# A change to a kernel

A Trainium2 kernel in raw Bass. Each change is traced through the code before it is run; then its result is given, and at the end why.

## The inputs

From the reference program:

~~~python
kernel_name = 'mk_adaln_d1_jaxref_r8_2598e1'
~~~

The reference program's inputs, by name, type and shape:

~~~text
L0_attn_x: float32 [16, 256, 256]
L0_attn_w0: float32 [2, 128, 128]
L0_attn_w1: float32 [2, 128, 128]
L0_attn_w2: float32 [2, 128, 128]
L0_attn_W_qkv: float32 [256, 768]
L0_attn_W_lr: float32 [256, 6]
L0_attn_b_lr: float32 [6]
L0_attn_W_proj: float32 [256, 256]
L0_attn_onorm_w: float32 [128]
L0_ffn_gate_w: float32 [64, 256]
L0_ffn_w_gate: float32 [64, 176, 256]
L0_ffn_w_up: float32 [64, 176, 256]
L0_ffn_w_down: float32 [64, 256, 176]
L0_ffn_sh_gate: float32 [352, 256]
L0_ffn_sh_up: float32 [352, 256]
L0_ffn_sh_down: float32 [256, 352]
L0_c: float32 [16, 256]
L0_wmod: float32 [256, 1536]
~~~

## The kernel

This version passes the check below. Parts that the changes do not touch are left out, as marked.

~~~python
from contextlib import ExitStack
import numpy as np
import concourse.bass as bass
from concourse import mybir
F32 = mybir.dt.float32
BF16 = mybir.dt.bfloat16
I32 = mybir.dt.int32
ACT = mybir.ActivationFunctionType
ALU = mybir.AluOpType
AX_X = mybir.AxisListType.X
P = 128
B, L, D = 16, 256, 256
H, HD = 2, 128
KD = D // P
N = B * L
UPB = L // P
NLR = 3 * H
CH = 64
NC = L // CH
BG = 4
NG = B // BG
E, TOPK = 64, 6
F, FS = 176, 352
CAP = 2 * ((N * TOPK + E - 1) // E)
CT = CAP // P
TT = N // P
# ... lines 27 to 32 stand in the diff
FIRST = 4
LATE = 2
ROW = D + 8
ZR = CT // 2
ROWS_KEPT = 10
# ... lines 38 to 48 left out
class PhaseSems:
    def __init__(self, nc):
        self.nc, self.taken = nc, []
    def __enter__(self):
        return self
# ... lines 54 to 59 stand in the diff
            self.nc.all_engine_barrier(sem_only=True)
class Sig:
    def __init__(self, sems, name, per, step=1, ahead=False):
        self.sem = sems.take(name)
        self.per, self.step, self.off = per, step, per if ahead else 0
# ... lines 65 to 83 left out
def make_identity(nc, pool, ident, done, value=1.0):
    pool.memset(ident, 0.0).then_inc(done, 1)
    pool.wait_ge(done, 1)
    pool.affine_select(out=ident, in_=ident, compare_op=ALU.not_equal, fill=value, base=0,
                       pattern=[[-1, P]], channel_multiplier=1).then_inc(done, 1)
def phase_qkv(nc, T, first, firstT, wproj, onorm, wgate):
    NX, NY = 5, 3
    NQ = 3 * D + NLR
    with ExitStack() as ctx:
        sems = ctx.enter_context(PhaseSems(nc))
        def sb(name, shape, dt=F32):
            return ctx.enter_context(nc.sbuf_tensor("q_" + name, shape, dt))
        def ps(name, shape, dt=F32):
            return ctx.enter_context(nc.psum_tensor("q_" + name, shape, dt))
        ident = sb("ident", [P, P])
# ... lines 99 to 117 left out
        low = sb("low", [P, TT, NLR])
        lr = sb("lr", [P, TT, NLR])
        tT = sb("tT", [P, 2, 3 * H, UPB, P])
        half = sb("half", [P, UPB, 4])
# ... lines 122 to 125 left out
        wload, id_done, consts, c_in, m_in, n_in, c_silu, m_made, m_kept, n_made, n_kept, n_out = (sems.take("q_" + n) for n in (
            "wload", "ident", "consts", "c_in", "m_in", "n_in", "c_silu", "m_made", "m_kept", "n_made", "n_kept", "n_out"))
        neg_d, exp_d, ln_d, lr_d, lr_out, first_in = (sems.take("q_" + n) for n in ("neg", "exp", "ln", "lr", "lr_out", "first_in"))
        x_in = [sems.take(f"q_x_in{i}") for i in range(NX)]
        kv_out = [sems.take(f"q_kv_out{i}") for i in range(NY)]
        t_out = [sems.take(f"q_t_out{i}") for i in range(2)]
        stat_d, aggr_d, var_d, root_d, xn_d = (sems.take("q_" + n) for n in ("stat", "aggr", "var", "root", "xn"))
        turned_h, kept_h, made_q, silu_d, zl_d = (sems.take("q_" + n) for n in ("th", "kh", "mq", "silu", "zl"))
        sq_d, sum_d, norm_d, eps_d, inv_d, scaled, turned_y, kept_y = (sems.take("q_" + n) for n in (
# ... lines 135 to 141 left out
        def _(sp):
# ... lines 143 to 146 left out
            def store_kv(b):
                sp.wait_ge(scaled, (b + 1) * UPB)
                rows = slice(b * L, (b + 1) * L)
# ... lines 150 to 155 left out
            def load_first(n):
                dst, key = (first, "") if n < 6 else (firstT, "T")
                w, b2 = n % 6 // 2, n % 2
                sp.dma_start(dst[:, w, 2 * b2:2 * b2 + 2, :], T[("w0", "w2", "w1")[w] + key].rearrange("h p n -> p h n")).then_inc(first_in, 16)
# ... lines 160 to 172 left out
            for s in steps:
# ... lines 174 to 185 left out
                if s == 11:
                    sp.dma_start(wproj[:, :, :], T["wproj"].rearrange("(k p) n -> p k n", p=P)).then_inc(first_in, 16)
                    sp.dma_start(onorm[:, :], T["onorm"].rearrange("(p a) -> p a", a=1)).then_inc(first_in, 16)
                    sp.dma_start(wgate[:, :, :], T["gateT"].rearrange("(k p) n -> p k n", p=P)).then_inc(first_in, 16)
# ... lines 190 to 200 left out
        def _(pool):
            make_identity(nc, pool, ident[:, :], id_done)
            pool.memset(half[:, :, :], 0.5).then_inc(consts, 1)
            pool.memset(mhalf[:, :], -0.5).then_inc(consts, 1)
            pool.wait_ge(consts, 2)
            for s in steps:
                if real(s - 2):
                    pool.wait_ge(sum_d, (s - 1) * UPB)
                    pool.tensor_tensor(nrm[:, :, :], ssum[:, :, :], half[:, :, :], ALU.pow).then_inc(norm_d, 1)
# ... lines 210 to 317 left out
        def _(v):
# ... lines 319 to 357 left out
                def step(ins):
                    ins.then_inc(n_kept, 1)
                    done[0] += 1
                    v.wait_ge(n_kept, done[0])
# ... lines 362 to 397 left out
            v.scalar_tensor_tensor(out=lr[:, :, :], in0=zl[:, :, :], scalar=0.0, in1=low[:, :, :],
                                   op0=ALU.max, op1=ALU.add).then_inc(lr_d, 1)
# ... lines 400 to 452 left out
def phase_fast_weights(nc, T, z, key, keys, mask, run, identf, ones, low, rows, dest, first, firstT, wproj, onorm, wgate):
# ... lines 454 to 457 left out
    LOTS, Q = 3, 4
    W0, W2, W1 = range(LOTS)
    M = LOTS * Q
    ITS = NG * NC
    RR = ROWS_KEPT
# ... lines 463 to 465 left out
    with ExitStack() as ctx:
        sems = ctx.enter_context(PhaseSems(nc))
        def sb(name, shape, dt=F32):
            return ctx.enter_context(nc.sbuf_tensor("f_" + name, shape, dt))
        def sig(name, per, step=1):
            return [Sig(sems, f"f_{name}{x}", per, step) for x in range(2)]
# ... lines 472 to 477 left out
        half = sb("half", [P, M])
# ... lines 479 to 517 left out
        consts, initn, firstsq, cleared, carrier = (sems.take("f_" + n) for n in (
# ... lines 519 to 538 left out
        filled, cleared_y, w_scaled, tables = (sems.take("f_side_" + n) for n in (
            "filled", "cleared_y", "w_scaled", "tables"))
        x_in = [sems.take(f"f_x_in{i}") for i in range(4)]
# ... lines 542 to 548 stand in the diff
            "oeps", "xeps", "x1", "norm", "rows", "pick", "place"))
        X1, NORM, ROWS, PICK, PLACE = 2, 2, 2, 6, 5
        block = ctx.enter_context(nc.Block(no_gpsimd_drain=True))
        qkvT = T["qkvT"].rearrange("j d (g x s c t) -> x j d g s c t", g=NG, x=2, s=2, c=NC)
        kvv = T["kv"].rearrange("(g x s c t) n -> x s g c t n", g=NG, x=2, s=2, c=NC)
        lrv = T["lr"].rearrange("(h t) (g x s u) n -> x s g u h t n", t=CH, g=NG, x=2, s=2)
# ... lines 555 to 557 left out
        CLEARS = N * TOPK // (P * ZR)
# ... lines 559 to 576 left out
        def _(sp):
            def load_kv(x, it):
# ... lines 579 to 584 left out
                if it or x:
                    for s2 in range(2):
                        rows = slice(CH * s2, CH * s2 + CH)
                        sp.dma_start(kv[rows, x, :], kvv[x, s2, g, c, :, :]).then_inc(k_in[x].sem, 16)
                        sp.dma_start(lr[rows, x, :], lrv[x, s2, g, c // 2, c % 2, :, :]).then_inc(k_in[x].sem, 16)
# ... lines 590 to 595 left out
            def load_x(i):
# ... lines 597 to 599 left out
                for s2 in range(2):
                    sp.dma_start(xin[CH * s2:CH * s2 + CH, i % 4, :], xv[i % 2, s2, g, c, :, :]).then_inc(x_in[i % 4], 16)
            def load_mod(x, g):
                if g >= 1:
                    sp.wait_ge(rows_d, ROWS * (g * 2 * NC + x - 1))
                for s2 in range(2):
                    sp.dma_start(md[CH * s2:CH * s2 + CH, x, :, :].rearrange("p j n -> p (j n)"),
                                 mv[x, s2, g:g + 1, 0:3, :].rearrange("a j n -> a (j n)").broadcast_to([CH, 3 * D])).then_inc(md_in[x], 16)
            def store_x1(i):
                sp.wait_ge(x1_d, X1 * (i + 1))
                sp.dma_start(T["xh"][i // 2, :, i % 2, 0, :], x1[:, i % 4, :]).then_inc(x1_out[i % 4], 16)
            def store_h(i):
                sp.wait_ge(kept_x, i + 1)
                sp.dma_start(T["xh"][i // 2, :, i % 2, 1, :], h2T[:, i % 4, :, :].rearrange("p k t -> p (k t)")).then_inc(h_out[i % 4], 16)
            def fill(e):
# ... lines 615 to 647 left out
        def _(pe):
            freed = [None, None]
            def spare_bank(b, sem, value):
                if freed[b] is not None:
                    pe.wait_ge(*freed[b])
                freed[b] = (sem, value)
# ... lines 654 to 677 left out
            def grad(x, m, b2, h):
                rows, cols = slice(CH * b2, CH * b2 + CH), slice(h * HD, (h + 1) * HD)
# ... lines 680 to 931 left out
        def _(v):
# ... lines 933 to 1034 left out
            def gate_x(x, it, b):
# ... lines 1036 to 1046 left out
                v.tensor_tensor(x1[:, i % 4, :], pg[:, :], xin[:, i % 4, :], ALU.add).then_inc(x1_d, 1)
# ... lines 1048 to 1055 left out
            def rows_x(x, it):
# ... lines 1057 to 1063 left out
                if i >= RR:
                    v.wait_ge(rows_out[i % RR // 2], 16 * TOPK * 2 * (i // RR))
                    v.wait_ge(turned_x, i - RR + 1)
                v.scalar_tensor_tensor(out=rows[:, i % RR, 0:D], in0=hm[:, :], scalar=roots[:, x, 2:3], in1=md[:, x, 1, :],
                                       op0=ALU.mult, op1=ALU.add).then_inc(rows_d, 1)
            def pick(x, it):
# ... lines 1070 to 1077 left out
                v.tensor_scalar(near[:, x, 0:TOPK], top[:, x, 0:TOPK], top[:, x, 0:1], LEAST, ALU.subtract, ALU.max).then_inc(pick_d, 1)
# ... lines 1079 to 1085 left out
                v.tensor_scalar(mask[:, i, :], marked[:, x, 0:E], 1.5, None, ALU.is_gt).then_inc(pick_d, 1)
                v.wait_ge(pick_d, PICK * (i + 1) - 1)
                v.wait_ge(pick_d, PICK * (i))
                v.tensor_tensor(run[:, i + 1, :], run[:, i, :], mask[:, i, :], ALU.add).then_inc(pick_d, 1)
            def place(x, it):
                i = tile_of(x, it)
                v.wait_ge(kept_l, i + 2)
                v.scalar_tensor_tensor(out=key[:, i, :], in0=lz[:, (i + 1) % 2, E:2 * E], scalar=float(KEEP), in1=ebase[:, :],
                                       op0=ALU.min, op1=ALU.add).then_inc(place_d, 1)
                v.wait_ge(place_d, PLACE * (i + 1) - 4)
                v.tensor_tensor(key[:, i, :], key[:, i, :], mask[:, i, :], ALU.mult).then_inc(place_d, 1)
                v.wait_ge(place_d, PLACE * (i + 1) - 3)
                v.max(keys[:, i, :], key[:, i, :]).then_inc(place_d, 1)
                v.wait_ge(place_d, PLACE * (i + 1) - 2)
                v.tensor_scalar(dest[:, i, :], keys[:, i, :], -1.0, None, ALU.add).then_inc(place_d, 1)
                if i == 0:
                    v.wait_ge(w_scaled, KD + 1)
                v.tensor_tensor(rows[:, i % RR, D:ROW], keys[:, i, :], code[:, i, :], ALU.add).then_inc(place_d, 1)
# ... lines 1104 to 1110 left out
        def _(pool):
            pool.memset(blank[:, :, :], 0.0).then_inc(tables, 1)
            pool.memset(half[:, :], 0.5).then_inc(consts, 1)
            for n, (dst, value) in enumerate(((identb, 1.0), (identf, 1.0), (beta_i, BETA), (gamma_l, GAMMA_L))):
                pool.memset(dst[:, :], 0.0).then_inc(cleared, 1)
                pool.wait_ge(cleared, n + 1)
                pool.affine_select(out=dst[:, :], in_=dst[:, :], compare_op=ALU.not_equal, fill=value, base=0,
                                   pattern=[[-1, P]], channel_multiplier=1).then_inc(consts, 1)
            pool.memset(gamma_r[:, :, :], 0.0).then_inc(cleared, 1)
            pool.wait_ge(cleared, 5)
            pool.affine_select(out=gamma_r[:, :, :], in_=gamma_r[:, :, :], compare_op=ALU.not_equal, fill=GAMMA_R, base=0,
                               pattern=[[0, Q], [-1, P]], channel_multiplier=1).then_inc(consts, 1)
            pool.memset(mhalf[:, :], -0.5).then_inc(tables, 1)
            pool.memset(ones[:, :], 1.0).then_inc(tables, 1)
            pool.memset(low[:, :], 1.0).then_inc(tables, 1)
            pool.memset(run[:, 0, :], 0.0).then_inc(tables, 1)
            pool.memset(z[:, :, E:EP], MARK).then_inc(tables, 1)
            pool.memset(near[:, :, TOPK:8], MARK).then_inc(tables, 1)
# ... lines 1129 to 1131 left out
            pool.memset(later[CH:P, :], float((L - CH) * TOPK)).then_inc(cleared, 1)
            pool.wait_ge(tables, 7)
            pool.wait_ge(cleared, 8)
            pool.affine_select(out=low[:, :], in_=low[:, :], compare_op=ALU.is_gt, fill=0.0, base=0,
                               pattern=[[1, P]], channel_multiplier=-1).then_inc(cleared, 1)
# ... lines 1137 to 1143 left out
            pool.tensor_tensor(wn0[:, :], wss[:, 0, :], half[:, :], ALU.pow).then_inc(initn, 1)
            def root_o(x, it):
# ... lines 1146 to 1149 left out
                pool.tensor_scalar(vary[:, x, 0:2], oss[:, x, :], HD * 1e-5, None, ALU.add).then_inc(oeps_d, 1)
                pool.wait_ge(oeps_d, i + 1)
                pool.tensor_tensor(roots[:, x, 0:2], vary[:, x, 0:2], mhalf[:, :], ALU.pow).then_inc(root_o_d, 1)
            def root_x(x, it):
# ... lines 1154 to 1157 left out
                pool.tensor_scalar(vary[:, x, 2:3], aggr[:, x, 1:2], 1e-5, None, ALU.add).then_inc(xeps_d, 1)
                pool.wait_ge(xeps_d, i + 1)
                pool.tensor_tensor(roots[:, x, 2:3], vary[:, x, 2:3], mhalf[:, 0:1], ALU.pow).then_inc(root_x_d, 1)
            def send(x, it, part):
                lo, hi = quota[2 * it + x]
                parts = [lo + (hi - lo) * n // 6 for n in (0, 1, 5, 6)]
                for j in range(parts[part], parts[part + 1]):
# ... lines 1165 to 1170 left out
                    pool.indirect_dma_start(out=T["buf"], out_offset=bass.IndirectOffsetOnAxis(dest[:, i, k:k + 1], 0),
                                            in_=rows[:, i % RR, :], in_offset=None).then_inc(rows_out[i % RR // 2], 16)
            def root(x, it):
                pool.wait_ge(ssd[x].sem, ssd[x].at(it, 1))
                pool.tensor_tensor(nb[:, x, :], ssb[:, x, :], half[:, :], ALU.pow).then_inc(n1[x].sem, 1)
            def row_root(x, it, m):
                cols = slice(m * Q, (m + 1) * Q)
                pool.wait_ge(wssd[x].sem, wssd[x].at(it, m + 1))
                pool.tensor_tensor(wnr[:, x, cols], wss[:, x, cols], half[:, 0:Q], ALU.pow).then_inc(wn1[x].sem, 1)
# ... lines 1180 to 1183 left out
            quota, sent = {}, 0
            for h in range(2 * (ITS + 6)):
                more = max(0, min(TOPK * (h - 6) - 1, TOPK * (TT - LATE)) - sent)
# ... lines 1187 to 1194 stand in the diff
    down = wexp[0:FH, :, UP:WROW].rearrange("p b (k n) -> p b k n", k=2)
    for c, key in enumerate(("wgT", "wuT")):
        sp.dma_start(up[:, bass.ds(buf, 1), :, c * F:(c + 1) * F].rearrange("p b k n -> p (b k) n"),
                     T[key].rearrange("e (k p) n -> e p k n", p=P)
                     [bass.ds(ex, 1), :, :, :].rearrange("e p k n -> (e p) k n")).then_inc(done, 16)
# ... lines 1200 to 1210 stand in the diff
        eidx = sb("eidx", [P, E])
        count = sb("count", [P, 2])
        counts = sb("counts", [P, P], BF16)
        upto = sb("upto", [P, 2 * E], BF16)
# ... lines 1215 to 1218 left out
        early = sb("early", [P, P], BF16)
        same = sb("same", [P, P], BF16)
        cross = sb("cross", [P, P], BF16)
# ... lines 1222 to 1233 left out
        outside = sb("outside", [P, 2, NT])
# ... lines 1235 to 1238 left out
        psE = ctx.enter_context(nc.psum_tensor("t_psE", [P, 512], F32))
        psT = ctx.enter_context(nc.psum_tensor("t_psT", [P, 512], F32))
        psL = ctx.enter_context(nc.psum_tensor("t_psL", [P, 2, NP], F32))
# ... lines 1242 to 1248 stand in the diff
        def _(v):
            n = [0]
            def step(ins, name=None):
                ins.then_inc(s_v, 1)
                n[0] += 1
                if name:
# ... lines 1255 to 1260 stand in the diff
            v.wait_ge(s_count, 1)
            step(v.tensor_scalar(whole[0:E, :], psN[0:E, 0:1], float(KEEP), float(RT - 1), ALU.min, ALU.add))
            step(v.tensor_scalar(total[:, :], psN[:, P:P + E], float(KEEP), None, ALU.min))
            settle()
            step(v.tensor_scalar(whole[0:E, :], whole[0:E, :], RT.bit_length() - 1, None, ALU.logical_shift_right))
            settle()
            step(v.tensor_scalar(count[0:E, 0:1], whole[0:E, :], 1.0, None, ALU.max))
# ... lines 1268 to 1283 stand in the diff
            settle()
            for c in range(TC):
                step(v.scalar_tensor_tensor(out=ended[:, 0, c, :], in0=end[:, 0:E], scalar=tcol[:, c:c + 1], in1=ones[:, 0:E],
# ... lines 1287 to 1289 left out
            settle()
# ... lines 1291 to 1294 left out
            settle()
            step(v.tensor_scalar(col[:, 1, :], step_no[:, :], float(RT), None, ALU.mult))
            step(v.tensor_scalar(back[:, :], step_no[:, :], 1.0, None, ALU.min))
            step(v.tensor_scalar(col[:, 4, :], col[:, 0, :], float(E - 1), 1.0, ALU.min, ALU.add))
            settle()
            step(v.tensor_tensor(left[:, :], left[:, :], col[:, 1, :], ALU.subtract))
            settle()
            step(v.tensor_scalar(left[:, :], left[:, :], 0.0, float(RT), ALU.max, ALU.min))
            settle()
# ... lines 1304 to 1331 left out
            step(v.tensor_scalar(outside[:, 1, :], psL[:, 1, 0:NT], lane[:, 0:1], BIG, ALU.is_le, ALU.mult))
            settle()
            step(v.tensor_tensor(beyond[:, :], outside[:, 0, :], outside[:, 1, :], ALU.max))
            for g in range(NG):
                v.wait_ge(s_rank, g + 1)
                step(v.tensor_scalar(valid[:, g * 2 * NC:(g + 1) * 2 * NC, :].rearrange("p (c x) e -> p x c e", x=2),
                                     psV[:, g, :].rearrange("p (x c e) -> p x c e", x=2, c=NC), float(CAP), None, ALU.is_lt))
            settle()
# ... lines 1340 to 1346 left out
        def _(sp):
            for ex in range(FIRST):
                load_expert(sp, T, wexp, ex, ex, s_w)
            sp.wait_ge(s_w, 48 * FIRST)
        @block.tensor
# ... lines 1352 to 1358 stand in the diff
            for c in range(TC):
                dst = psV[0:1, 2, c * P:(c + 1) * P]
                pe.matmul(dst, colb[:, 0, c:c + 1], perm_s[:, :], start=True, stop=False)
# ... lines 1362 to 1366 left out
            def table(a, n):
                return cols[:, a:a + n, :, :].rearrange("p a c j -> p (a c j)")
            pe.matmul(psT[:, 0:NP], same_s[:, :], table(0, 1), start=True, stop=False)
# ... lines 1370 to 1376 stand in the diff
                    dst = psV[:, g, x * NC * E:(x + 1) * NC * E].rearrange("p (c e) -> p c e", c=NC)
                    mine = mask[:, g * 2 * NC + x:g * 2 * NC + x + 2 * NC - 1:2, :]
                    pe.matmul(dst, early[:, :], mine, start=True, stop=False)
                    pe.matmul(dst[:, 1:NC, :], same[:, :], upto_c[:, 2 * g + x, 1:NC, :], start=False, stop=False)
                    pe.matmul(dst, cross[:, :], all_c[:, 2 * g + x, :].unsqueeze(1).broadcast_to([P, NC, E]), start=False, stop=False)
                    mm = pe.matmul(dst, ones[:, :], ahead[:, 2 * g + x, :].unsqueeze(1).broadcast_to([P, NC, E]), start=False, stop=True)
                mm.then_inc(s_rank, 1)
        @block.gpsimd
# ... lines 1385 to 1425 stand in the diff
        sems = ctx.enter_context(PhaseSems(nc))
        def sb(name, shape, dt=F32):
            return ctx.enter_context(nc.sbuf_tensor("e_" + name, shape, dt))
        def ps(name, shape, dt=F32):
            return ctx.enter_context(nc.psum_tensor("e_" + name, shape, dt))
        xg = [sb(f"xg{i}", [P, ROW]) for i in range(GB)]
# ... lines 1432 to 1445 stand in the diff
        ring = wexp[:, :, :].rearrange("p b n -> p (b n)")
        psX = ps("psX", [P, 2, 512])
        psGU = ps("psGU", [P, 2, 512])
        psH = ps("psH", [P, 2, 512])
        psD = ps("psD", [P, 2, 512])
        carrier, a_carrier, w_in, ready, present, up_kept, down_kept, rank_d, mine_d, goes_d = (sems.take("e_" + n) for n in (
            "carrier", "a_carrier", "w_in", "ready", "present", "up_kept", "down_kept", "rank", "mine", "goes"))
# ... lines 1453 to 1459 stand in the diff
        block = ctx.enter_context(nc.Block(no_gpsimd_drain=True))
        def numbers(engine, table, lo, hi, n):
            _, values = nc.values_load_multi_w_load_instructions(
# ... lines 1463 to 1466 left out
        def real(n, lag):
            return 0 <= n - lag < NT
        @block.sync
        def _(sp):
# ... lines 1471 to 1473 left out
            for ex in range(FIRST, NB):
                load_expert(sp, T, wexp, ex, ex, w_in)
                sp.wait_ge(w_in, (ex - FIRST + 1) * 48)
                sp.sem_inc(ready, 1)
            def load_pair(q):
                sp.dma_start(xh[:, q, :, :, :].rearrange("p t a d -> p (t a d)"),
                             T["xh"][q, :, :, :, :].rearrange("p t a d -> p (t a d)")).then_inc(next_in, 16)
            PER = (E - NB) // (XR - 2)
            for q in range(XR - 2):
                with sp.Fori(NB + q * PER, NB + (q + 1) * PER) as ex:
                    sp.wait_ge(dp, sp.value_load(freed[0:1, bass.ds(ex, 1)], min_val=1, max_val=TILES_AHEAD + NT))
# ... lines 1485 to 1491 left out
            sp.dma_start(wdn[0:TAIL, KS - 1, :], T["sdT"][(KS - 1) * P:FS, :]).then_inc(next_in, 16)
# ... lines 1493 to 1496 left out
        def _(pool):
            pool.iota(rank[:, :], pattern=[[1, TOPK]], base=1, channel_multiplier=0,
                      allow_small_or_imprecise_dtypes=True).then_inc(rank_d, 1)
            def has_come(m):
                pool.wait_ge(ready, pool.value_load(need[0:1, 2 * m + 1:2 * m + 2], min_val=1, max_val=E))
# ... lines 1502 to 1504 left out
            for n in range(NT):
# ... lines 1506 to 1510 left out
                pool.indirect_dma_start(out=T["y"], out_offset=bass.IndirectOffsetOnAxis(goes[:, n:n + 1], 0),
                                        in_=eo[:, n % OB, :], in_offset=None,
                                        bounds_check=N * TOPK - 1, oob_is_err=False).then_inc(out[n % OB], 16)
        @block.tensor
        def _(pe):
# ... lines 1516 to 1536 left out
            def turn_h(n):
# ... lines 1538 to 1540 left out
                pe.transpose(psH[0:FH, n % 2, P:2 * P], hh[:, n % 2, FH:F], ident[:, :]).then_inc(hp, 1)
# ... lines 1542 to 1564 left out
        def _(act):
# ... lines 1566 to 1574 left out
            def keep_out(n):
                act.wait_ge(dp, thru(n))
                if n >= OB:
                    act.wait_ge(out[n % OB], n // OB * 16)
                act.activation(eo[:, n % OB, :], psD[:, n % 2, 0:D], ACT.Copy).then_inc(eod, 1)
            rows, experts = {}, {}
# ... lines 1581 to 1606 left out
            for n in range(-4, NT + 2, 2):
# ... lines 1608 to 1628 left out
                    keep_out(n - 1)
                if real(n, -4):
                    keep_x(n + 4)
# ... lines 1632 to 1639 stand in the diff
                v.sem_inc(s, TILES_AHEAD)
            def weights(n):
                part, tiles = n // 4, slice(n % 4 * 8, n % 4 * 8 + 8)
                pt, wt = p[:, tiles, 0:E], mask[:, tiles, :]
                if part == 0:
                    v.tensor_reduce(tot[:, tiles], pt, AX_X, ALU.add).then_inc(tot_d, 1)
# ... lines 1646 to 1648 left out
                elif part == 2:
                    v.wait_ge(chosen_d, n - 7)
                    v.tensor_reduce(den[:, tiles], pt, AX_X, ALU.add).then_inc(sum_d, 1)
                elif n == 12:
                    v.wait_ge(sum_d, 4)
                    v.scalar_tensor_tensor(out=den[:, :], in0=tot[:, :], scalar=1e-20, in1=den[:, :], op0=ALU.mult, op1=ALU.add).then_inc(den_d, 1)
# ... lines 1655 to 1657 left out
                elif part == 4:
                    v.wait_ge(den_d, 2)
                    v.tensor_tensor(pt, pt, valid[:, tiles, :], ALU.mult).then_inc(valid_d, 1)
# ... lines 1661 to 1673 left out
            def weigh(n):
                if n < WEIGHTS:
                    weights(n)
                if WEIGHTS <= n < WEIGHTS + TT * TOPK:
# ... lines 1678 to 1683 left out
                    v.scalar_tensor_tensor(out=picked[:, m % 2, :], in0=key[:, t, :], scalar=keys[:, t, k:k + 1], in1=p[:, t, 0:E],
                                           op0=ALU.is_equal, op1=ALU.mult, accum_out=wk[:, k, t:t + 1]).then_inc(weighed, 1)
# ... lines 1686 to 1689 left out
            def leave(n):
                v.wait_ge(mine_d, n + 1)
                v.tensor_scalar(goes[:, n:n + 1], xg[n % GB][:, ROW - 1:ROW], mine[:, n % 2:n % 2 + 1], beyond[:, n:n + 1],
                                ALU.add, ALU.max).then_inc(goes_d, 1)
# ... lines 1694 to 1700 left out
            for n in range(-4, NT + 2, 2):
# ... lines 1702 to 1714 left out
                if real(n, 0):
                    hidden(n + 1)
                    experts.update(numbers(mybir.EngineType.DVE, need, 1, E, n))
# ... lines 1718 to 1727 stand in the diff
            return ctx.enter_context(nc.psum_tensor("c_" + name, shape, dt))
        g = sb("g", [P, GR, TOPK, D])
        gb = sb("gb", [P, 2, 2, D])
# ... lines 1731 to 1733 left out
        acc = sb("acc", [P, 3, TOPK, D])
# ... lines 1735 to 1740 left out
        made_gu, silu_d, hs_d, turned, kept, made_d, weighed, gate_d, summed = (sems.take("c_" + n) for n in (
            "gu", "silu", "hs", "turned", "kept", "made", "weighed", "gate", "summed"))
        g_in = [sems.take(f"c_g_in{i}") for i in range(GR)]
        gb_in = [sems.take(f"c_gb_in{i}") for i in range(4)]
        out = [sems.take(f"c_out{i}") for i in range(4)]
        block = ctx.enter_context(nc.Block(no_gpsimd_drain=True))
        yv = T["y"].rearrange("(g x s c t k) d -> x s g c t (k d)", g=NG, x=2, s=2, c=NC, k=TOPK)
        ov = T["out"].rearrange("(g x s) (c t) d -> x s g c t d", x=2, s=2, c=NC)
        mv = T["mod"].rearrange("(g x s) j n -> x s g j n", x=2, s=2)
        def halves():
            return ((0, slice(0, CH)), (1, slice(CH, P)))
# ... lines 1752 to 1754 left out
        def _(sp):
            def load_gb(x, grp):
                if grp >= 2:
                    sp.wait_ge(gate_d, (grp - 1) * 2 * NC - 1 + x)
                for s2, rows in halves():
                    sp.dma_start(gb[rows, x, grp % 2, :], mv[x, s2, grp:grp + 1, 3, :].broadcast_to([CH, D])).then_inc(gb_in[2 * x + grp % 2], 16)
            def load(t):
                x, grp, c = t % 2, t // (2 * NC), t // 2 % NC
                if t >= GR:
                    sp.wait_ge(weighed, (t - GR + 1) * TOPK)
                for s2, rows in halves():
# ... lines 1766 to 1771 stand in the diff
                sp.wait_ge(out[i], 32 * (TT // 4))
        @block.tensor
        def _(pe):
            def gate_up(t):
                if t >= 2:
                    pe.wait_ge(hs_d, t - 1)
                for ps_, lo in ((psG, 0), (psU, FS)):
                    for k in range(KD):
                        mm = pe.matmul(ps_[:, t % 2, 0:FS], xh[:, t // 2, t % 2, 1, k * P:(k + 1) * P], wsh[:, k, lo:lo + FS], start=(k == 0), stop=(k == KD - 1))
                mm.then_inc(made_gu, 1)
            def turn(t):
                pe.wait_ge(hs_d, t + 1)
                if t >= 2:
                    pe.wait_ge(kept, t - 1)
                for k in range(KS):
                    n = P if k < KS - 1 else TAIL
                    mm = pe.transpose(psT[0:n, t % 2, k * P:(k + 1) * P], hs[:, t % 2, k * P:k * P + n], ident[:, :])
                mm.then_inc(turned, 1)
            def down(t):
                pe.wait_ge(kept, t + 1)
                if t >= 2:
                    pe.wait_ge(weighed, (t - 2) * TOPK + 1)
# ... lines 1794 to 1805 left out
        def _(act):
# ... lines 1807 to 1811 left out
            def keep(t):
# ... lines 1813 to 1816 left out
                act.activation(hsT[0:TAIL, t % 2, KS - 1, :], psT[0:TAIL, t % 2, (KS - 1) * P:KS * P], ACT.Copy).then_inc(kept, 1)
            def store(t):
                act.wait_ge(summed, t + 1)
                for s2, rows in halves():
                    act.dma_start(ov[t % 2, s2, t // (2 * NC), t // 2 % NC, :, :], y[rows, t % 4, :]).then_inc(out[t % 4], 16)
# ... lines 1822 to 1829 left out
        def _(v):
# ... lines 1831 to 1835 left out
            def weigh(t, k):
# ... lines 1837 to 1842 left out
                else:
                    v.wait_ge(weighed, t * TOPK + k)
                    before = acc[:, t % 3, k - 1, :]
                v.scalar_tensor_tensor(out=acc[:, t % 3, k, :], in0=g[:, t % GR, k, :], scalar=wk[:, k, t:t + 1], in1=before,
                                       op0=ALU.mult, op1=ALU.add).then_inc(weighed, 1)
# ... lines 1848 to 1854 left out
        def _(pool):
            for t in range(TT):
                x, grp = t % 2, t // (2 * NC)
                pool.wait_ge(weighed, (t + 1) * TOPK)
# ... lines 1859 to 1861 left out
                pool.tensor_tensor(gated[:, t % 2, :], acc[:, t % 3, TOPK - 1, :], gb[:, x, grp % 2, :], ALU.mult).then_inc(gate_d, 1)
# ... lines 1863 to 1865 left out
                pool.tensor_tensor(y[:, t % 4, :], gated[:, t % 2, :], xh[:, t // 2, t % 2, 0, :], ALU.add).then_inc(summed, 1)
SCRATCH_KIND = "Internal"
def scratch_shapes():
    return {"mod": (B, 4, D), "kv": (N, 2 * D), "lr": (P, TT, NLR), "qkvT": (3 * H, HD, N),
            "xh": (TT // 2, P, 2, 2, D), "buf": (BUF_ROWS, ROW), "y": (N * TOPK, D)}
def program(nc, T):
    with ExitStack() as ctx:
        def kept(name, shape, dt=F32):
            return ctx.enter_context(nc.sbuf_tensor(name, shape, dt))
        first = kept("first", [P, 3, 4, P])
        firstT = kept("firstT", [P, 3, 4, P])
        wproj = kept("wproj", [P, KD, D])
        onorm = kept("onorm", [P, 1])
        wgate = kept("wgate", [P, KD, E])
        phase_qkv(nc, T, first, firstT, wproj, onorm, wgate)
        z = kept("z", [P, TT, E + 2])
        key = kept("key", [P, TT, E])
        keys = kept("keys", [P, TT, 8])
        mask = kept("mask", [P, TT, E], BF16)
        run = kept("run", [P, TT + 1, E], BF16)
        ident = kept("ident", [P, P])
        ones = kept("ones", [P, P], BF16)
# ... lines 1888 to 1894 stand in the diff
        beyond = kept("beyond", [P, NT])
        need = kept("need", [1, 2 * NT], I32)
        first_row = kept("first_row", [1, 2 * NT], I32)
        freed = kept("freed", [1, E], I32)
# ... lines 1899 to 1908 stand in the diff
        ("wproj", "L0_attn_W_proj", None), ("onorm", "L0_attn_onorm_w", None),
        ("gateT", "L0_ffn_gate_w", (1, 0)), ("wgT", "L0_ffn_w_gate", (0, 2, 1)), ("wuT", "L0_ffn_w_up", (0, 2, 1)),
        ("wdT", "L0_ffn_w_down", (0, 2, 1)), ("sgT", "L0_ffn_sh_gate", (1, 0)), ("suT", "L0_ffn_sh_up", (1, 0)),
        ("sdT", "L0_ffn_sh_down", (1, 0)), ("cT", "L0_c", (1, 0)), ("wmod", "L0_wmod", None)]
def kernel(**inputs):
# ... lines 1914 to 1919 left out
    for key, name, perm in _INS:
        a = _np.asarray(inputs[name])
        a = _np.ascontiguousarray(a if perm is None else _np.transpose(a, perm))
        arrays[f"in_{key}"] = a
        tensors[key] = nc.dram_tensor(f"in_{key}", a.shape, _mybir.dt.from_np(a.dtype), kind="ExternalInput").ap()
    for key, shape in scratch_shapes().items():
        tensors[key] = nc.dram_tensor(f"scratch_{key}", shape, F32, kind=SCRATCH_KIND).ap()
    tensors["out"] = nc.dram_tensor("out_0_dram", (B, L, D), F32, kind="ExternalOutput").ap()
# ... lines 1928 to 1930 left out
~~~

## The check

Each version is built for the chip and then run in the instruction-level simulator with its race detector on. The run must end, and the outputs must be finite and agree with the reference within bounds. A version can fail by a data race, a semaphore race, a deadlock, NaN or inf, wrong values, a read of memory that it has not written, or a refusal by the build. The simulator fills memory that was never written with NaN and refuses most reads of bytes that still belong to an earlier tile. The race detector takes semaphore waits and drains, with what follows from them, as order. Queue order serves between TensorE's matmuls and transposes, except in the row-tile case below; on another engine it does not order a compute instruction's write after an earlier compute instruction's read, whatever the distance. It also counts as data races, when nothing orders them, two engines on one PSUM bank and 32-partition quadrant, reads included; two matmuls from different row tiles of one tiling mode into one bank and quadrant; and two Pool instructions in which different Q7 cores both read or both write the same 16 partitions, the cores being counted from each operand's start partition. A wait on an engine's compute instruction covers its earlier compute instructions. Most reads of SBUF or PSUM bytes last written under another tensor's name are refused, padding included.

## Change 1, to the kernel above

~~~diff
--- before.py
+++ after.py
@@ -27,6 +27,7 @@
 RT = P // 2
 NT = -(-((N * TOPK + E * (RT - 1)) // RT) // 16) * 8
 WRING = 8
+OB = 4
 UP = 2 * F * KD
 WROW = UP + 2 * D
 IN_RANGE = "route clips the table's entries to these bounds"
@@ -54,6 +55,8 @@
     def take(self, name):
         self.taken.append(self.nc.alloc_semaphore(name))
         return self.taken[-1]
+    def adopt(self, open_ones):
+        self.taken.extend(open_ones)
     def __exit__(self, *failed):
         if not failed[0]:
             self.nc.clear_and_free_semaphores(self.taken)
@@ -542,7 +545,7 @@
         md_in = [sems.take(f"f_md_in{i}") for i in range(2)]
         x1_out = [sems.take(f"f_x1_out{i}") for i in range(4)]
         h_out = [sems.take(f"f_h_out{i}") for i in range(4)]
-        rows_out = [sems.take(f"f_rows_out{i}") for i in range(RR // 2)]
+        rows_out = [nc.alloc_semaphore(f"f_rows_out{i}") for i in range(RR // 2)]
         osq_d, on_d, kept_o, kept_x, kept_l, turned_o, made_p, turned_x, made_l, root_o_d, root_x_d = (sems.take("f_side_" + n) for n in (
             "osq", "on", "kept_o", "kept_x", "kept_l", "turned_o", "made_p", "turned_x", "made_l", "root_o", "root_x"))
         oeps_d, xeps_d, x1_d, norm_d, rows_d, pick_d, place_d = (sems.take("f_side_" + n) for n in (
@@ -1187,8 +1190,7 @@
                 quota[h], sent = (sent, sent + more), sent + more
             in_order(POOL_ORDER, {
                 "root_o": root_o, "root_x": root_x, "send": send,"root": root, "row_root": row_root, "renorm": renorm})
-            for i in range(RR // 2):
-                pool.wait_ge(rows_out[i], 16 * TOPK * len([j for j in range(TT - LATE) if j % RR // 2 == i]))
+    return rows_out
 def load_expert(sp, T, wexp, ex, buf, done):
     FH = F // 2
     up = wexp[:, :, 0:UP].rearrange("p b (k n) -> p b k n", k=KD)
@@ -1200,11 +1202,12 @@
     sp.dma_start(down[:, bass.ds(buf, 1), :, :].rearrange("p b k n -> p (b k) n"),
                  T["wdT"].rearrange("e (k p) n -> e p k n", p=FH)
                  [bass.ds(ex, 1), :, :, :].rearrange("e p k n -> (e p) k n")).then_inc(done, 16)
-def phase_route(nc, T, ident, z, mask, run, ones, low, valid, slot, beyond, need, first_row, freed, wexp, rows, dest):
+def phase_route(nc, T, ident, z, mask, run, ones, low, valid, slot, beyond, need, first_row, freed, wexp, rows, dest, rows_out):
     TC = -(-NT // RT)
     NP = TC * RT
     with ExitStack() as ctx:
         sems = ctx.enter_context(PhaseSems(nc))
+        sems.adopt(rows_out)
         def sb(name, shape, dt=F32):
             return ctx.enter_context(nc.sbuf_tensor("t_" + name, shape, dt))
         whole = sb("whole", [P, 1], I32)
@@ -1242,7 +1245,6 @@
         psV = ctx.enter_context(nc.psum_tensor("t_psV", [P, 4, 512], F32))
         s_pool, s_count, s_end, s_row, s_left, s_v, s_exp, s_rank, s_w, s_sent = (sems.take("t_" + n) for n in (
             "pool", "count", "end", "row", "left", "v", "exp", "rank", "w", "sent"))
-        s_half = sems.take("t_half")
         block = ctx.enter_context(nc.Block(no_gpsimd_drain=True))
         marks = {}
         @block.vector
@@ -1255,6 +1257,8 @@
                     marks[name] = n[0]
             def settle():
                 v.wait_ge(s_v, n[0])
+            step(v.tensor_tensor(upto[0:E, 0:E], low[0:E, 0:E], ident[0:E, 0:E], ALU.add))
+            step(v.tensor_copy(upto[0:E, E:2 * E], ident[0:E, 0:E]))
             step(v.memset(freed[:, 0:WRING], TILES_AHEAD))
             step(v.tensor_tensor(pairs[:, :], ident[:, 0:RT], ident[:, RT:P], ALU.add))
             step(v.tensor_copy(perm[:, :].rearrange("p (j h) -> p j h", h=2), ident[:, :].rearrange("p (h j) -> p j h", h=2)))
@@ -1268,16 +1272,24 @@
             settle()
             step(v.tensor_scalar(counts[0:E, :], ones[0:E, :], count[0:E, 0:1], None, ALU.mult), "counts")
             step(v.tensor_scalar(perm_s[:, :], perm[:, :], float(STRETCH), None, ALU.mult))
+            step(v.memset(same[:, :], 0.0))
+            step(v.memset(cross[:, :], 0.0))
+            step(v.tensor_copy(early[:, :], low[:, :]))
+            settle()
+            for h in range(2):
+                half = slice(h * CH, (h + 1) * CH)
+                step(v.memset(same[half, half], 1.0))
+            step(v.memset(cross[0:CH, CH:P], 1.0))
+            step(v.memset(early[0:CH, CH:P], 0.0))
             tiles = mask[:, :, :].rearrange("p (g c x) e -> p g x c e", g=NG, x=2)
             earlier = upto_c[:, :, :, :].rearrange("p (g x) c e -> p g x c e", x=2)
             for g in range(NG):
                 step(v.tensor_copy(earlier[:, g, :, 1, :], tiles[:, g, :, 0, :]))
-            v.wait_ge(s_pool, 8)
+            v.wait_ge(s_pool, 3)
             step(v.tensor_scalar(tcol[RT:P, :], tcol[RT:P, :], float(1 - P), None, ALU.add))
             step(v.tensor_scalar(lane[RT:P, :], lane[RT:P, :], -float(RT), None, ALU.add))
-            v.wait_ge(s_half, 2)
+            settle()
             step(v.tensor_scalar(same_s[:, :], same[:, :], float(STRETCH), None, ALU.mult))
-            settle()
             step(v.tensor_scalar(minus[:, :], lane[:, 0:1], -1.0, None, ALU.mult))
             v.wait_ge(s_end, 1)
             step(v.tensor_copy(end[:, :], psE[:, 0:2 * E]))
@@ -1352,7 +1364,6 @@
         def _(pe):
             pe.matmul(psN[0:E, 0:1], run[:, TT, :], ones[:, 0:1], start=True, stop=True)
             pe.matmul(psN[:, P:P + E], ones[:, :], run[:, TT, :], start=True, stop=True).then_inc(s_count, 1)
-            pe.wait_ge(s_pool, 5)
             pe.wait_ge(s_v, marks["counts"])
             pe.matmul(psE[:, 0:2 * E], counts[0:E, :], upto[0:E, :], start=True, stop=True).then_inc(s_end, 1)
             pe.wait_ge(s_v, marks["colb"])
@@ -1370,7 +1381,6 @@
             pe.matmul(psT[:, 0:NP], same[:, :], table(1, 1), start=False, stop=False)
             pe.matmul(psT[:, 0:NP], same[:, :], table(2, 1), start=False, stop=True)
             pe.matmul(psL[:, :, :].rearrange("p a n -> p (a n)"), same[:, :], table(2, 2), start=True, stop=True).then_inc(s_left, 1)
-            pe.wait_ge(s_half, 5)
             pe.wait_ge(s_v, marks["ahead"])
             for g in range(NG):
                 for x in range(2):
@@ -1385,41 +1395,21 @@
         def _(pool):
             pool.iota(eidx[:, :], pattern=[[1, E]], base=0, channel_multiplier=0,
                       allow_small_or_imprecise_dtypes=True).then_inc(s_pool, 1)
-            pool.memset(upto[:, 0:E], 1.0).then_inc(s_pool, 1)
-            pool.memset(upto[:, E:2 * E], 0.0).then_inc(s_pool, 1)
-            pool.wait_ge(s_pool, 3)
-            pool.affine_select(out=upto[:, 0:E], in_=upto[:, 0:E], compare_op=ALU.is_gt, fill=0.0, base=1,
-                               pattern=[[1, E]], channel_multiplier=-1).then_inc(s_pool, 1)
-            pool.affine_select(out=upto[:, E:2 * E], in_=upto[:, E:2 * E], compare_op=ALU.not_equal, fill=1.0, base=0,
-                               pattern=[[-1, E]], channel_multiplier=1).then_inc(s_pool, 1)
             pool.iota(tcol[:, :], pattern=[[P, TC]], base=0, channel_multiplier=2,
                       allow_small_or_imprecise_dtypes=True).then_inc(s_pool, 1)
             pool.iota(lane[:, :], pattern=[[1, 2]], base=0, channel_multiplier=1,
                       allow_small_or_imprecise_dtypes=True).then_inc(s_pool, 1)
-            pool.memset(same[:, :], 0.0).then_inc(s_pool, 1)
-            pool.memset(cross[:, :], 0.0).then_inc(s_pool, 1)
-            pool.wait_ge(s_pool, 9)
-            for h in range(2):
-                half = slice(h * CH, (h + 1) * CH)
-                if h:
-                    pool.wait_ge(s_half, h)
-                pool.memset(same[half, half], 1.0).then_inc(s_half, 1)
-            pool.wait_ge(s_half, 2)
-            pool.memset(cross[0:CH, CH:P], 1.0).then_inc(s_half, 1)
-            pool.wait_ge(s_half, 3)
-            pool.tensor_copy(early[:, :], low[:, :]).then_inc(s_half, 1)
-            pool.wait_ge(s_half, 4)
-            pool.memset(early[0:CH, CH:P], 0.0).then_inc(s_half, 1)
             for i in range(TT - LATE, TT):
                 for k in range(TOPK):
                     pool.indirect_dma_start(out=T["buf"], out_offset=bass.IndirectOffsetOnAxis(dest[:, i, k:k + 1], 0),
                                             in_=rows[:, i % ROWS_KEPT, :], in_offset=None).then_inc(s_sent, 16)
             pool.wait_ge(s_sent, 16 * TOPK * LATE)
-def phase_experts(nc, T, ident, slot, beyond, need, first_row, freed, p, mask, valid, key, keys, wk, wexp, wsh, wdn, xh):
+            for i in range(ROWS_KEPT // 2):
+                pool.wait_ge(rows_out[i], 16 * TOPK * len([j for j in range(TT - LATE) if j % ROWS_KEPT // 2 == i]))
+def phase_experts(nc, T, ident, slot, beyond, need, first_row, freed, p, mask, valid, key, keys, wk, wexp, wsh, wdn, xh, eo, goes):
     NB = WRING
     FH = F // 2
     GB = 8
-    OB = 4
     SEEN = 6
     WEIGHTS = 28
     with ExitStack() as ctx:
@@ -1432,14 +1422,12 @@
         rank = sb("rank", [P, TOPK])
         ranked = sb("ranked", [P, 2, TOPK])
         mine = sb("mine", [P, 2])
-        goes = sb("goes", [P, NT], I32)
         tot = sb("tot", [P, TT])
         den = sb("den", [P, TT])
         xT = sb("xT", [P, 4, KD, P])
         sgm = sb("sgm", [P, 2, F])
         hh = sb("hh", [P, 2, F])
         hT = sb("hT", [P, 2, 2, P])
-        eo = sb("eo", [P, OB, D])
         picked = sb("picked", [P, 2, E])
         up2 = sb("up2", [P, 2, UP])
         down2 = sb("down2", [FH, 2, 2 * D])
@@ -1453,7 +1441,7 @@
         tot_d, chosen_d, sum_d, den_d, valid_d, weight_d = (sems.take("e_" + n) for n in (
             "tot", "chosen", "sum", "den", "valid", "weight"))
         gi = [sems.take(f"e_gi{i}") for i in range(GB)]
-        out = [sems.take(f"e_out{i}") for i in range(OB)]
+        out = [nc.alloc_semaphore(f"e_out{i}") for i in range(OB)]
         xp, xd, gup, sgd, hd, hp, htd, dp, eod = (sems.take("e_" + n) for n in (
             "xp", "x", "gup", "sg", "h", "hp", "ht", "dp", "eo"))
         weighed, next_in = sems.take("e_weighed"), sems.take("e_next_in")
@@ -1632,8 +1620,6 @@
                     keep_x(n + 5)
                 if real(n, -8):
                     load_x(n + 9, 1)
-            for b in range(OB):
-                act.wait_ge(out[b], 16 * (NT // OB))
         @block.vector
         def _(v):
             for s in (hd, htd):
@@ -1718,10 +1704,12 @@
                     keep_down(n)
                     keep_down(n + 1)
             v.wait_ge(weighed, TT * TOPK)
-def phase_combine(nc, T, ident, wk, wsh, wdn, xh):
+    return out
+def phase_combine(nc, T, ident, wk, wsh, wdn, xh, placed):
     GR = 5
     with ExitStack() as ctx:
         sems = ctx.enter_context(PhaseSems(nc))
+        sems.adopt(placed)
         def sb(name, shape, dt=F32):
             return ctx.enter_context(nc.sbuf_tensor("c_" + name, shape, dt))
         def ps(name, shape, dt=F32):
@@ -1766,6 +1754,8 @@
                     sp.dma_start(g[rows, t % GR, :, :].rearrange("p k d -> p (k d)"), yv[x, s2, grp, c, :, :]).then_inc(g_in[t % GR], 16)
                 if t % (2 * NC) < 2:
                     load_gb(x, grp)
+            for s in placed:
+                sp.wait_ge(s, 16 * (NT // OB))
             for t in range(TT):
                 load(t)
             for i in range(4):
@@ -1888,7 +1878,7 @@
         low = kept("low", [P, P], BF16)
         rows = kept("rows", [P, ROWS_KEPT, ROW])
         dest = kept("dest", [P, TT, 8], I32)
-        phase_fast_weights(nc, T, z, key, keys, mask, run, ident, ones, low, rows, dest, first, firstT, wproj, onorm, wgate)
+        rows_out = phase_fast_weights(nc, T, z, key, keys, mask, run, ident, ones, low, rows, dest, first, firstT, wproj, onorm, wgate)
         valid = kept("valid", [P, TT, E], BF16)
         wk = kept("wk", [P, TOPK, TT])
         slot = kept("slot", [P, NT])
@@ -1899,10 +1889,13 @@
         wsh = kept("wsh", [P, KD, 2 * FS])
         wdn = kept("wdn", [P, KS, D])
         xh = kept("xh", [P, XR, 2, 2, D])
+        eo = kept("eo", [P, OB, D])
+        goes = kept("goes", [P, NT], I32)
         with nc.sbuf_tensor("wexp", [P, WRING, WROW], F32) as wexp:
-            phase_route(nc, T, ident, z, mask, run, ones, low, valid, slot, beyond, need, first_row, freed, wexp, rows, dest)
-            phase_experts(nc, T, ident, slot, beyond, need, first_row, freed, z, mask, valid, key, keys, wk, wexp, wsh, wdn, xh)
-        phase_combine(nc, T, ident, wk, wsh, wdn, xh)
+            phase_route(nc, T, ident, z, mask, run, ones, low, valid, slot, beyond, need, first_row, freed, wexp, rows, dest, rows_out)
+            placed = phase_experts(nc, T, ident, slot, beyond, need, first_row, freed, z, mask, valid, key, keys, wk, wexp, wsh, wdn, xh,
+                                   eo, goes)
+        phase_combine(nc, T, ident, wk, wsh, wdn, xh, placed)
 _INS = [("x", "L0_attn_x", None), ("w0", "L0_attn_w0", None), ("w1", "L0_attn_w1", None), ("w2", "L0_attn_w2", None),
         ("w0T", "L0_attn_w0", (0, 2, 1)), ("w1T", "L0_attn_w1", (0, 2, 1)), ("w2T", "L0_attn_w2", (0, 2, 1)),
         ("wqkv", "L0_attn_W_qkv", None), ("wlr", "L0_attn_W_lr", None), ("blr", "L0_attn_b_lr", None),
~~~

### Trace

1. Hunks in order.
- `OB = 4` becomes a module constant.
- `adopt` extends `taken` with semaphores made elsewhere.
- `rows_out` (5 semaphores) comes from `nc.alloc_semaphore`, outside the fast-weight phase's `sems`. Pool's five closing waits there go, and the list is returned.
- `phase_route` takes and adopts `rows_out`; `s_half` is gone.
- Vector now builds `upto`, `same`, `cross` and `early`. Its wait becomes `s_pool` 3, and one `settle()` moves before `same_s`.
- PE loses waits on `s_pool` 5 and `s_half` 5.
- Pool keeps three iotas and the late sends, then makes the five `rows_out` waits.
- `eo` and `goes` become kept tensors. `out` in experts is allocated outside its `sems`, and ACT's final waits go.
- Combine adopts `placed`, and SP waits on it before its loads.

2. Do the `rows_out` targets match the increments? TT = 32 and LATE = 2, so the early tiles are 0..29. Semaphore 0 gets tiles 0, 1, 10, 11, 20, 21: 6 tiles × 6 sends × 16 = 576. Semaphore 4 gets 8, 9, 18, 19, 28, 29: also 576. The new wait is `16 * TOPK * len([j ... if j % ROWS_KEPT // 2 == i])` = 16·6·6 = 576. Vector's reuse wait at i = 30, `16 * TOPK * 2 * (i // RR)`, is 16·6·2·3 = 576, met by the early sends alone. The late sends increment `s_sent`, so nothing foreign can fill `rows_out`.

3. What do sends still in flight at the phase boundary touch? They read `rows` and `dest`, both made by `kept`, and write `T["buf"]`. No printed line of route writes `rows` or `dest`. Route's own sends read slots 0 and 1 and columns 30 and 31 of `dest`, written by Vector before the boundary. The readers of `buf` are in experts, beyond Pool's `rows_out` and `s_sent` waits and the block's end. The rows whose storage is released with the fast phase are not sources of these DMAs.

4. Are the semaphores cleared while increments are pending? Fast weights clears only its `taken`, which no longer holds `rows_out`. Route adopts them, and `clear_and_free_semaphores` runs after the block in which Pool saw all five at 576. No increment is left. `s_sent` is at 16·6·2 = 192 by its own wait.

5. Does Vector compute the same `upto`? `low` keeps j − p > 0 (base 0), so it is strictly upper. Adding `ident` gives j ≥ p. The old select kept j − p + 1 > 0, which is j ≥ p too. The second half is an identity, as the old `not_equal` fill made it. Only `[0:E]` is written, and the printed matmul reads `upto[0:E, :]` only. Both inputs start at partition 0 in SBUF, so the two-quadrant warning of the Trainium skill's VectorE page does not arise. `ident` here is the tensor passed as `identf`, finished before the boundary.

6. Does PE see `upto` without `s_pool` 5? The two upto steps are the first two calls to `step`, and the "counts" step comes later. `pe.wait_ge(s_v, marks["counts"])` counts them, since `n[0]` rises on every step. The Vector body stands before the tensor body, so the mark exists when PE is traced.

7. `same`, `cross`, `early`. Full memsets and the copy come first, then `settle()`, then `same[0:64,0:64]`, `same[64:128,64:128]`, `cross[0:64,64:128]` = 1 and `early[0:64,64:128]` = 0. The write after write is closed by a semaphore wait, not by queue order. The values equal Pool's old ones: `early` keeps j > p except across halves.
The `same_s` step reads `same` after the moved `settle()`. `minus` reads `lane[:, 0:1]`, whose edit on `lane[RT:P]` stands before the same `settle()`. Dropping the later one opens nothing, since `same_s` and `minus` are independent.

8. PE's reads of these. The first use of `same` follows `marks["colb"]`, whose step must follow `end`, after the construction. For `early` and `cross` the wait is `marks["ahead"]`. That step is not printed. However, the same matmul group also reads `upto_c`, whose copies stand after the new memsets. In any case PE has already waited for `colb`, which lies after the memsets on Vector. A wait covers Vector's earlier instructions, so both are ordered.

9. `s_pool` now ends at 3: `eidx`, `tcol`, `lane`. Vector waits for 3 and then edits `tcol` and `lane`. Pool reaches the iotas without any wait, so there is no cycle. No other wait on `s_pool` or `s_half` is printed; the left-out lines of route cannot be checked. The three iotas write different tensors from partition 0, so the same cores own the same partitions.

10. Experts' results. NT = 447 rounded up through 28·8 = 224, and OB = 4, so each `out[b]` receives 56 DMAs × 16 = 896. The wait in combine is `16 * (NT // OB)` = 896. ACT's slot wait at n = 223 is 55·16 = 880, unchanged. DMAs in flight at the boundary read `eo` and `goes`, kept and untouched by combine, and write `T["y"]`. The printed reader of `y` is SP's `load`, and all loads stand after `for s in placed: sp.wait_ge(...)`. The order rests on completion semaphores, which the Trainium skill's DMA page gives as the ordering an author has. Combine's tensors may overlay `xg` or `wexp`, which these DMAs do not read.

11. `placed` is cleared at combine's end, after SP's waits; experts' clear does not include it. `return out` names the experts list; the combine list `out` is local to that function.

12. Space. In experts `eo` and `goes` only move, so the sum stays. Combine gains 4096 + 896 = 4992. With XR = 16 (its pair index reaches 15), the kept bytes are:
- first, firstT, wproj, onorm, wgate: 14852
- z through dest: 38592
- valid through freed: 10496
- wsh, wdn, xh: 74240
- eo, goes: 4992

That is 143172. Combine has g 30720, gb 4096, acc 18432, y 4096, gated 2048, hs 2816, hsT 3072, plus one silu buffer of 2816: 68096. The sum is 211268 against about 212992 (208 KiB on the SBUF page). It fits by some 1.7 KB. The shapes of the five buffers after acc in that list, from y to silu, are inferred from their indexing, since their declarations are left out. Experts at 138180 + 38912 + 32976 = 210068 shows that a sum near this is admitted. Route stands at 182084 with wexp, leaving about 30 KB for its mostly small tables.

13. Weighing. Counts of 576 and 896 agree, every asynchronous source is kept, and the tables equal the old ones behind `s_v`. The riskiest new access is combine's load of `y` while experts' scatters may still be landing; `sp.wait_ge(s, 16 * (NT // OB))` closes it. What remains is the thin space margin in combine and unseen waits in route. The forecast is a pass.

Verdict before the run: it passes the check (chance of passing: 88 in 100).

### Result

The version passed the check. It also gave the right result on a Trainium2 chip.

## Why change 1 passed

A near version failed with a data race:

~~~text
RaceCondition: Single-core race (core 0)
READ(t_same) without proper synchronization with prior op WRITE(t_same) which is DVE instruction #2101, but this READ is only synchronized with DVE instructions through #2100.
Prior Instruction I-18572 : DVE Memset wait:S[t_v]>=14 out=[dt.bfloat16@t_same_set:[[128, 64], [1, 64]]] mode=Const constant=16256  update:S[t_v]++1
[cut]
~~~

From that version to this one:

~~~diff
--- before.py
+++ after.py
@@ -1289,6 +1289,6 @@
             step(v.tensor_scalar(tcol[RT:P, :], tcol[RT:P, :], float(1 - P), None, ALU.add))
             step(v.tensor_scalar(lane[RT:P, :], lane[RT:P, :], -float(RT), None, ALU.add))
+            settle()
             step(v.tensor_scalar(same_s[:, :], same[:, :], float(STRETCH), None, ALU.mult))
-            settle()
             step(v.tensor_scalar(minus[:, :], lane[:, 0:1], -1.0, None, ALU.mult))
             v.wait_ge(s_end, 1)
~~~

Moving the tables `same`, `cross` and `early` from Pool to Vector turns a cross-engine wait into a same-engine read after write. Vector writes the quarters with `step(v.memset(same[half, half], 1.0))`, then reads the whole tensor in `same_s`. Removing `v.wait_ge(s_half, 2)` removed the old protection. In this version `settle()`, that is `v.wait_ge(s_v, n[0])`, stands directly before the `same_s` step and covers both memsets.

The near version has that `settle()` one line lower, after `same_s`. Its message names a write of `t_same`, a 64 by 64 memset with `wait:S[t_v]>=14`. Counting `step` calls: 5 at the start, `whole`, `total`, the shift, `count`, `counts`, `perm_s`, two full memsets and the copy make 14. The instruction carrying that wait is therefore likely the first quarter memset. The reader is cut off, likely `same_s`, since the moved `settle()` is the only difference.

The deciding rule comes from the message: a Vector read needs a wait or an explicit drain covering the earlier Vector write. The Trainium skill's VectorE page agrees that the DRAIN does not make this safe, though it measured one intervening op as enough; several lie between here, so harm by the near version on a chip is not shown.

The trace in hindsight. Step 7 decided it: it put `same_s` after the moved `settle()`, and the near version shows that this order matters. Step 13 ranked the load of `y` as riskiest, while the failure at hand lay at `same_s`, which step 7 had closed without naming the race. The recount agrees: 576, 896, 880, NT = 224, kept bytes 143172, combine 68096, sum 211268, margin about 1,600 bytes.

Step 8 assumed where the `colb` and `ahead` steps stand. Step 9 left unseen waits open, and step 12 inferred five buffer shapes and XR. The pass settles that this version builds and fits and that no wait hangs; it does not confirm the inferred shapes.

To carry over. When table building moves from Pool to Vector, check that a semaphore wait or an explicit drain covering the last write of each table stands between that write and Vector's first read of it, not after that read.
